# A change to a kernel

A Trainium2 kernel in Tile. Each change is traced through the code before it is run; then its result is given, and at the end why.

## The inputs

The reference program's inputs, by name, type and shape:

~~~text
x: float32 [64, 64, 512]
cond_1024: float32 [64, 256]
L0_cond_W3: float32 [256, 512]
L0_cond_b3: float32 [512]
L0_cond_W2: float32 [512, 512]
L0_cond_b2: float32 [512]
L0_ffn_W_base: float32 [512, 512]
L0_ffn_b_base: float32 [512]
L0_ffn_A_s: float32 [512, 16]
L0_ffn_B_s: float32 [16, 512]
L0_ffn_A_r: float32 [6, 512, 16]
L0_ffn_B_r: float32 [6, 16, 512]
L0_ffn_W_router: float32 [512, 6]
L0_ffn_b_router: float32 [6]
~~~

## The kernel

This version passes the check below.

~~~python
from contextlib import ExitStack
from types import SimpleNamespace
import concourse.bass as bass
import concourse.tile as tile
from concourse import mybir
from concourse.bass import ts
from concourse.masks import make_identity
from concourse._compat import with_exitstack
F32 = mybir.dt.float32
AF = mybir.ActivationFunctionType
ALU = mybir.AluOpType
AX = mybir.AxisListType
PSUM = bass.MemoryType.PSUM
P = 128
B, N, D, Q = 64, 64, 512, 256
E, R, TOP_K = 6, 16, 2
T = B * N
TB = 512
NB = T // (2 * TB)
BB = 2 * TB // N
NH = N // 2
NS = TB // P
NC = D // P
KH = NC // 2
DH = D // 2
NQ = Q // P
CHUNKS = (0, 2, 1, 3)
R2 = TB // 2
G = E + 1
GR = G * R
HC = GR + E
GB = GR + 1
@with_exitstack
def adaln_ffn(ctx: ExitStack, tc: tile.TileContext, xa, x0, x1, head, w3, w2, wb, a, bcat, bb, br, outT):
    nc = tc.nc
    const = ctx.enter_context(tc.tile_pool(name="const", bufs=1))
    xpool = ctx.enter_context(tc.tile_pool(name="x", bufs=3))
    mid = ctx.enter_context(tc.tile_pool(name="mid", bufs=1))
    tmp = ctx.enter_context(tc.tile_pool(name="tmp", bufs=1))
    small = ctx.enter_context(tc.tile_pool(name="small", bufs=1))
    ps_p = ctx.enter_context(tc.tile_pool(name="ps_p", bufs=6, space=PSUM))
    ps_h = ctx.enter_context(tc.tile_pool(name="ps_h", bufs=1, space=PSUM))
    xs, vs, ss = {}, {}, {}
    pair_tags = ("u", "u22", "u21", "u12")
    def temps(name):
        return {n: tmp.tile([P, KH, TB], F32, tag=n, name=f"{n}_{name}") for n in pair_tags}
    def load_x(k):
        xs[k] = xpool.tile([P, NC, 2, TB], F32, tag="x", name=f"x_{k}")
        for c in CHUNKS:
            nc.sync.dma_start(xs[k][:, c].rearrange("p h t -> p (h t)"), x1[k, c])
    def first_rows(c):
        return xs[0][:, c].rearrange("p (g h n) -> p g h n", g=2 if c else 4, h=2)
    def loaded(src, shape, name):
        t = const.tile(shape, F32, tag=name, name=name)
        nc.sync.dma_start(t, src)
        return t
    def load_weight(src, name):
        t = const.tile([P, NC, D], F32, tag=name, name=name)
        for c in range(NC):
            nc.sync.dma_start(t[:, c, :], src[ts(c, P), :])
        return t
    NH0 = NQ * B + 2 * NC
    head_sb = const.tile([P, NH0 + NQ * P], F32, tag="head_sb", name="head_sb")
    cond_sb = head_sb[:, : NQ * B].rearrange("p (c b) -> p c b", c=NQ)
    b3_sb, b2_sb = (head_sb[:, NQ * B + n * NC : NQ * B + (n + 1) * NC] for n in range(2))
    w3_sb = const.tile([P, NC - 1, NQ, P], F32, tag="w3_sb", name="w3_sb")
    w3_of = [head_sb[:, NH0:].rearrange("p (c f) -> p c f", c=NQ)] + [w3_sb[:, f] for f in range(NC - 1)]
    w2_sb = const.tile([P, NC, D], F32, tag="w2_sb", name="w2_sb")
    xs[0] = xpool.tile([P, NC, 2 * TB], F32, tag="x", name="x_0")
    ones = nc.const_aps.tensor(1.0, (P, TB), mybir.dt.bfloat16)
    scratch = const.tile([P, 1], F32, tag="scratch", name="scratch")
    def load_x0(c, g):
        nc.sync.dma_start(xs[0][:, c, ts(g, TB)], x0[2 * c + g - 1])
    def load_xa(n):
        nc.sync.dma_start(xs[0][:, 0, ts(n, TB // 2)], xa[n])
    def load_w2(c):
        nc.sync.dma_start(w2_sb[:, c, :], w2[ts(c, P), :])
    nc.sync.dma_start(head_sb, head)
    nc.scalar.activation(scratch, ones[:, :1], AF.Relu)
    load_xa(0)
    load_w2(0)
    load_xa(1)
    nc.sync.dma_start(w3_sb, w3)
    for c in range(1, NC):
        load_x0(c, 0)
        load_w2(c)
        load_x0(c - 1, 1)
    load_x0(NC - 1, 1)
    a_sb = loaded(a, [P, NC, HC], "a_sb")
    br_sb = loaded(br.partition_broadcast(P), [P, E], "br_sb")
    wb_sb = load_weight(wb, "wb_sb")
    bcat_sb = const.tile([GB, D], F32, tag="bcat_sb", name="bcat_sb")
    nc.sync.dma_start(bcat_sb[:GR], bcat)
    load_x(1)
    nc.sync.dma_start(bcat_sb[GR:], bb)
    ident = const.tile([P, P], F32, tag="ident", name="ident")
    make_identity(nc, ident)
    tri = const.tile([P, E, E], F32, tag="tri", name="tri")
    nc.gpsimd.memset(tri, 0.0)
    for e in range(1, E):
        nc.gpsimd.memset(tri[:, e, :e], 1.0)
    def weight_sums(w, name):
        b11, b12 = w[:, :KH, :DH], w[:, :KH, DH:]
        b21, b22 = w[:, KH:, :DH], w[:, KH:, DH:]
        all_t = const.tile([P, 4, KH, DH], F32, tag=name, name=name)
        t = [all_t[:, i] for i in range(4)]
        steps = [
            lambda: nc.vector.tensor_tensor(t[0], b12, b11, ALU.subtract),
            lambda: nc.vector.tensor_tensor(t[1], b22, t[0], ALU.subtract),
            lambda: nc.vector.tensor_tensor(t[2], b22, b12, ALU.subtract),
            lambda: nc.vector.tensor_tensor(t[3], b21, t[1], ALU.subtract),
        ]
        return {1: b11, 2: b21, 3: b22, 4: t[3], 5: t[0], 6: t[1], 7: t[2], "sums": all_t}, steps
    def inner_weight_side(it, b, engine=nc.vector):
        return [
            lambda: engine.tensor_tensor(it[:, 0], b(0, 1), b(0, 0), ALU.subtract),
            lambda: engine.tensor_tensor(it[:, 1], b(1, 1), it[:, 0], ALU.subtract),
            lambda: engine.tensor_tensor(it[:, 2], b(1, 1), b(0, 1), ALU.subtract),
            lambda: engine.tensor_tensor(it[:, 3], b(1, 0), it[:, 1], ALU.subtract),
        ]
    def inner_weights(w, t, groups):
        low = w.rearrange("p (o k) m -> p o k m", k=KH)
        place, steps = {}, []
        for it, outer, engine in groups:
            if outer == (1, 2):
                b = lambda c, m: low[:, :, c, ts(m, P)]
            elif outer == (3,):
                b = lambda c, m: t[3][:, c, ts(m, P)].unsqueeze(1)
            else:
                step = 3 // (len(outer) - 1)
                b = lambda c, m, step=step: t["sums"][:, ::step, c, ts(m, P)]
            place.update((o, (it, n)) for n, o in enumerate(outer))
            steps.append(inner_weight_side(it, b, engine))
        def side(o, n):
            b = {1: t[o][:, 0, :P], 2: t[o][:, 1, :P], 3: t[o][:, 1, P:]}
            it, i = place[o]
            return b[n] if n in b else it[:, {5: 0, 6: 1, 7: 2, 4: 3}[n], i]
        return side, steps
    def product(ps, i, j, w, s, start=True):
        for c in range(KH):
            nc.tensor.matmul(
                ps, w[i][:, c, ts(j, P)], s[i][:, c, :], start=start and c == 0, stop=c == KH - 1,
                skip_group_check=True,
            )
    q_sb = const.tile([P, NC, B], F32, tag="q_sb", name="q_sb")
    def idle(n):
        p = ps_p.tile([P, TB], F32, tag="pp", name="idle")
        for _ in range(n):
            nc.tensor.matmul(p, ones[:, :P], ones, start=True, stop=True)
    def embed(fs, name):
        pq = ps_h.tile([P, len(fs), B], F32, tag="ph", name=name)
        for n, f in enumerate(fs):
            for c in range(NQ):
                nc.tensor.matmul(
                    pq[:, n], w3_of[f][:, c], cond_sb[:, c, :], start=(c == 0), stop=(c == NQ - 1)
                )
        for n, f in enumerate(fs):
            nc.scalar.activation(q_sb[:, f, :], pq[:, n], AF.Relu, bias=b3_sb[:, f : f + 1])
    def modulate(k):
        vs[k] = v = xs[k]
        vsum = small.tile([P, NC, BB], F32, tag="vsum", name=f"vsum_{k}")
        nq = small.tile([P, NC, BB], F32, tag="nq", name=f"nq_{k}")
        def sums(c, half):
            bs = ts(half, BB // 2)
            xc = v[:, c].rearrange("p h (b n) -> p b h n", n=NH)[:, bs]
            q = q_sb[:, c, ts(k, BB)]
            if half == 0 and c == CHUNKS[0]:
                nc.vector.tensor_scalar(nq, q_sb[:, :, ts(k, BB)], float(N), None, ALU.mult)
            nc.vector.tensor_reduce(vsum[:, c, bs], xc, AX.XY, ALU.add)
            nc.vector.tensor_tensor(vsum[:, c, bs], vsum[:, c, bs], q[:, bs], ALU.mult)
        def batch(c, b):
            x = v[:, c, :, ts(b, NH)]
            nc.scalar.activation(x, x, AF.Identity, bias=vsum[:, c, b : b + 1], scale=nq[:, c, b : b + 1])
        return ({c: [lambda c=c, n=n: sums(c, n) for n in range(2)] for c in CHUNKS},
                {c: [lambda c=c, b=b: batch(c, b) for b in range(BB)] for c in CHUNKS})
    def batches_of(c, lo, hi):
        x = first_rows(c)
        n = BB // x.shape[1]
        x = x[:, lo // n, :, lo % n * NH : (lo % n + hi - lo) * NH]
        return x.rearrange("p h (b n) -> p h b n", n=NH)
    def batch_sums(vsum, c, lo, hi):
        n = min(hi - lo, BB // first_rows(c).shape[1])
        for b in range(lo, hi, n):
            xc = batches_of(c, b, b + n).rearrange("p h b n -> p b h n")
            nc.vector.tensor_reduce(vsum[:, c, b : b + n], xc, AX.XY, ALU.add)
    def modulate_group(v, vsum, c, lo, hi):
        nb = hi - lo
        batch_sums(vsum, c, lo, hi)
        xc = batches_of(c, lo, hi)
        vc = v[:, c, :, lo * NH : hi * NH].rearrange("p h (b n) -> p h b n", n=NH)
        sc = vsum[:, c, lo:hi]
        for h in range(2):
            nc.vector.scalar_tensor_tensor(
                vc[:, h], xc[:, h], float(N), sc.unsqueeze(2).to_broadcast([P, nb, NH]), ALU.mult, ALU.add
            )
        q = q_sb[:, c, lo:hi].unsqueeze(1).unsqueeze(3).to_broadcast([P, 2, nb, NH])
        nc.vector.tensor_tensor(vc, vc, q, ALU.mult)
    def modulate_scalar(v, vsum, nq, c, lo, hi):
        batch_sums(vsum, c, lo, hi)
        nc.vector.tensor_scalar(nq[:, c, lo:hi], q_sb[:, c, lo:hi], float(N), None, ALU.mult)
        nc.vector.tensor_tensor(vsum[:, c, lo:hi], vsum[:, c, lo:hi], q_sb[:, c, lo:hi], ALU.mult)
        for b in range(lo, hi):
            nc.scalar.activation(
                v[:, c, :, ts(b, NH)], batches_of(c, b, b + 1)[:, :, 0], AF.Identity,
                bias=vsum[:, c, b : b + 1], scale=nq[:, c, b : b + 1],
            )
    def row_sums(a, name, cols=slice(0, TB)):
        all_s = mid.tile([P, 4, KH, TB], F32, tag=name, name=name)
        s = [all_s[:, i, :, cols] for i in range(4)]
        a11, a12, a21, a22 = a[:, :KH, 0, cols], a[:, KH:, 0, cols], a[:, :KH, 1, cols], a[:, KH:, 1, cols]
        def steps(c=slice(0, KH), fourth=nc.vector):
            return [
                lambda: nc.vector.tensor_tensor(s[0][:, c], a21[:, c], a22[:, c], ALU.add),
                lambda: nc.vector.tensor_tensor(s[1][:, c], s[0][:, c], a11[:, c], ALU.subtract),
                lambda: nc.vector.tensor_tensor(s[2][:, c], a11[:, c], a21[:, c], ALU.subtract),
                lambda: fourth.tensor_tensor(s[3][:, c], a12[:, c], s[1][:, c], ALU.subtract),
            ]
        return {1: a11, 2: a12, 3: s[3], 4: a22, 5: s[0], 6: s[1], 7: s[2], "sums": all_s}, steps
    behind = []
    def fill(n):
        for _ in range(min(n, len(behind))):
            for step in behind.pop(0):
                step()
    def prepare(k, also=()):
        if k == NB:
            return
        sums, batches = modulate(k)
        made = []
        def row_step(c, n):
            if not made:
                ss[k], row_steps = row_sums(vs[k], "s")
                made.extend(row_steps(slice(c, c + 1)) for c in range(KH))
            made[c][n]()
        early, late = ([lambda c=c, n=n: row_step(c, n) for n in range(4)] for c in range(KH))
        c0, c1, c2, c3 = CHUNKS
        pairs = [batches[c][b : b + 2] for c in CHUNKS for b in range(0, BB, 2)]
        for places, steps in (((4, 4 if k == 1 else 5), sums[c1]), ((16, 16), sums[c2]), ((19, 20), sums[c3]),
                              ((25, 27, 29, 31), early)):
            for n, step in zip(places, steps):
                pairs[n].insert(0, step)
        for n, step in enumerate(also):
            pairs[n if n < 4 else 12 + n].append(step)
        behind.extend([step] for step in sums[c0])
        behind.extend(pairs)
        behind.extend([step] for step in late + prepare_inner(k))
    def inner_row_steps(to, a, engine=nc.vector):
        return [
            lambda: engine.tensor_tensor(to(0), a(0, 1), a(1, 1), ALU.add),
            lambda: engine.tensor_tensor(to(1), to(0), a(0, 0), ALU.subtract),
            lambda: engine.tensor_tensor(to(2), a(0, 0), a(0, 1), ALU.subtract),
            lambda: engine.tensor_tensor(to(3), a(1, 0), to(1), ALU.subtract),
        ]
    def prepare_inner(k):
        s = {}
        def places():
            s["sums"] = mid.tile([P, 4, 4, R2], F32, tag="inner_s", name=f"inner_s_{k}")
            s["first"] = mid.tile([P, 4, 1, R2], F32, tag="inner_s1", name=f"inner_s1_{k}")
        def late_places():
            s["two"] = mid.tile([P, 4, 1, R2], F32, tag="inner_s1", name=f"inner_two_{k}")
            late = mid.tile([P, 4, KH, TB], F32, tag="sy", name=f"inner_late_{k}").rearrange("p n k t -> p (n k t)")
            s["four"] = late[:, : 4 * R2].rearrange("p (n o t) -> p n o t", n=4, o=1)
            s["e3"] = late[:, 4 * R2 : 8 * R2].rearrange("p (j t) -> p j t", j=KH)
        steps = lambda g, a, engine=nc.vector: inner_row_steps(lambda n: s[g][:, n], a, engine)
        of = lambda h: lambda c, r: vs[k][:, KH + c, h, ts(r, R2)].unsqueeze(1)
        where = {1: ("first", 0), 2: ("two", 0), 4: ("four", 0), 5: ("sums", 0), 6: ("sums", 1), 7: ("sums", 2),
                 3: ("sums", 3)}
        def side(o, n):
            a = ss[k][o]
            direct = {1: a[:, 0, :R2], 2: a[:, 1, :R2], 4: a[:, 1, R2:]}
            if n in direct:
                return direct[n]
            g, i = where[o]
            return s[g][:, {5: 0, 6: 1, 7: 2, 3: 3}[n], i]
        inner[k] = dict(s=side, e3=lambda: s["e3"], places=late_places,
                        late=steps("two", of(0), nc.gpsimd) + steps("four", of(1), nc.gpsimd))
        first = steps("first", lambda c, r: vs[k][:, c, 0, ts(r, R2)].unsqueeze(1))
        first.insert(0, places)
        return first + steps("sums", lambda c, r: ss[k]["sums"][:, :, c, ts(r, R2)])
    def relu(y, f, h, src, cols=slice(0, TB)):
        nc.scalar.activation(y[:, f, h, cols], src, AF.Relu, bias=b2_sb[:, f : f + 1])
    def first_mixed(y):
        vs[0] = v = xpool.tile([P, NC, 2, TB], F32, tag="x", name="v_0")
        vsum = small.tile([P, NC, BB], F32, tag="vsum", name="vsum_0")
        nq = small.tile([P, NC, BB], F32, tag="nq", name="nq_0")
        half, cols = BB // 2, BB // 2 * NH
        other = slice(cols, TB)
        s, s_steps = row_sums(v, "s", other)
        def part(p, c, f, lo, hi):
            nc.tensor.matmul(
                p[:, :, lo * NH : hi * NH], w2_sb[:, c, ts(f, P)], v[:, c, :, lo * NH : hi * NH],
                start=(c == 0 and lo == 0), stop=(c == NC - 1), skip_group_check=True,
            )
        def without_sums(c):
            for j in range(KH):
                nc.tensor.matmul(
                    px[:, j], w2_sb[:, c, ts(j, P)], v[:, c, 0, other],
                    start=(c == 0 and j == 0), stop=(c % KH == KH - 1),
                    skip_group_check=True,
                )
        idle(8)
        embed([0], "pq0")
        idle(2)
        p0 = [ps_p.tile([P, 2, cols], F32, tag="pp", name=f"py_{f}") for f in range(NC)]
        px = ps_p.tile([P, KH, cols], F32, tag="pp", name="yx_0")
        p1 = mid.tile([P, 4, 1, R2], F32, tag="inner_s1", name="p1_0").rearrange("p n o t -> p (n o t)")
        p1 = p1[:, : KH * cols].rearrange("p (j t) -> p j t", j=KH)
        for c in range(NC):
            pieces = ((0, half // 2), (half // 2, half)) if c == 0 else ((0, half),)
            for lo, hi in pieces:
                modulate_group(v, vsum, c, lo, hi)
                for f in range(NC):
                    part(p0[f], c, f, lo, hi)
                if c == 0 and lo == 0:
                    embed(range(1, NC), "pq")
            if c > 0:
                modulate_scalar(v, vsum, nq, c - 1, half, BB)
            if c == KH:
                for n in range(KH):
                    without_sums(n)
        nc.scalar.copy(p1, px)
        modulate_scalar(v, vsum, nq, NC - 1, half, BB)
        for f in range(NC):
            nc.scalar.activation(y[:, f, :, :cols], p0[f], AF.Relu, bias=b2_sb[:, f : f + 1])
        for c in range(KH, NC):
            without_sums(c)
        load_x(2)
        for step in t2_steps + inner_steps[:4] + s_steps():
            step()
        prepare(1, tb_steps + inner_steps[4:])
        fill(1)
        pairs = temps(0)
        for j in range(KH):
            relu(y, j, 0, px[:, j], other)
        banks = [ps_p.tile([P, KH, cols], F32, tag="pp", name=f"y{n}_0") for n in "ywz"]
        for j in range(KH):
            f1, f2 = j, KH + j
            temp = lambda n: pairs[n][:, j, :cols]
            py, pw, pz = (p[:, j] for p in banks)
            u, r, r1, r2 = temp("u"), temp("u22"), temp("u21"), temp("u12")
            product(py, 6, j, t2, s, start=j == 0)
            nc.vector.tensor_tensor(u, py, p1[:, j], ALU.add)
            product(pw, 5, j, t2, s, start=j == 0)
            nc.vector.tensor_tensor(r, pw, u, ALU.add)
            product(pz, 7, j, t2, s, start=j == 0)
            nc.vector.tensor_tensor(r, pz, r, ALU.add)
            relu(y, f2, 1, r, other)
            fill(1)
            product(pw, 3, j, t2, s, start=False)
            nc.vector.tensor_tensor(r2, pw, u, ALU.add)
            relu(y, f2, 0, r2, other)
            fill(1)
            product(pz, 4, j, t2, s, start=False)
            nc.vector.tensor_tensor(r1, pz, u, ALU.add)
            relu(y, f1, 1, r1, other)
            fill(1)
    def first_inner(k, y):
        order = (1, 5, 6, 7, 2, 3, 4)
        prepare(k + 1)
        t_side, s_side = inner_t, inner[k]["s"]
        inner[k]["places"]()
        pairs, e3 = temps(k), inner[k]["e3"]()
        p1, p5, u, v7 = (pairs[n] for n in ("u", "u22", "u21", "u12"))
        plus = {1: None, 5: None, 6: p1, 7: u, 2: p1, 3: e3, 4: v7}
        out = {1: p1, 5: p5, 6: u, 7: v7, 2: p1, 3: e3, 4: v7}
        lo, hi = slice(0, TB // 2), slice(TB // 2, TB)
        bank = {}
        add = lambda o, a, b: nc.vector.tensor_tensor(o, a, b, ALU.add)
        def open_banks(t):
            for n in "ab":
                bank[n, t] = ps_p.tile([P, TB], F32, tag="pp", name=f"i{n}_{k}_{t}")
        def q(n, t):
            o = order[t]
            b, cols = {1: ("a", lo), 2: ("a", lo), 5: ("a", hi), 3: ("a", hi), 6: ("b", lo), 7: ("b", hi), 4: ("b", hi)}[n]
            nc.tensor.matmul(
                bank[b, t][:, cols], t_side(o, n), s_side(o, n), start=n == 1, stop=True,
                skip_group_check=True,
            )
        def seed_y(t):
            nc.scalar.copy(bank["b", t][:, lo], bank["a", t][:, lo])
        def seed_z(t):
            nc.scalar.copy(bank["b", t][:, hi], bank["b", t][:, lo])
        def take_w5(t):
            o = order[t]
            r, w5 = out[o][:, 1, hi], bank["a", t][:, hi]
            if plus[o] is None:
                nc.scalar.copy(r, w5)
            else:
                add(r, w5, plus[o][:, 1, hi])
        def take_u(t):
            o = order[t]
            c, y = out[o][:, 1, lo], bank["b", t][:, lo]
            if plus[o] is None:
                nc.scalar.copy(c, y)
            else:
                add(c, y, plus[o][:, 1, lo])
        def take_22(t):
            r = out[order[t]][:, 1, hi]
            add(r, bank["b", t][:, hi], r)
        def take_1(t):
            o = order[t]
            a, c, e = bank["a", t], out[o], plus[o]
            if e is c:
                add(c[:, :, lo], a.rearrange("p (j t) -> p j t", j=KH), c[:, :, lo])
                return
            if e is None:
                nc.scalar.copy(c[:, 0, lo], a[:, lo])
            else:
                add(c[:, 0, lo], a[:, lo], e[:, 0, lo])
            add(c[:, 1, lo], a[:, hi], c[:, 1, lo])
        def take_21(t):
            o = order[t]
            c, z, e = out[o][:, 0, hi], bank["b", t][:, hi], plus[o]
            if e is None:
                nc.scalar.copy(c, z)
            else:
                add(c, z, e[:, 0, hi])
        def relus(c, f, h, cols=slice(0, TB), js=range(KH)):
            for j in js:
                relu(y, f + j, h, c[:, j, cols], cols)
        open_banks(0)
        open_banks(1)
        for t in range(2):
            q(1, t)
            q(5, t)
            seed_y(t)
            take_w5(t)
        q(2, 0)
        q(6, 0)
        take_u(0)
        seed_z(0)
        q(3, 0)
        q(6, 1)
        take_u(1)
        seed_z(1)
        q(7, 0)
        take_22(0)
        q(2, 1)
        for step in inner[k]["late"]:
            step()
        fill(2)
        for t in range(2, 7):
            open_banks(t)
            take_1(t - 2)
            q(1, t)
            q(5, t)
            seed_y(t)
            q(4, t - 2)
            take_21(t - 2)
            q(7, t - 1)
            take_22(t - 1)
            if t > 2:
                take_u(t - 1)
            take_w5(t)
            fill(1)
            q(3, t - 1)
            q(6, t)
            seed_z(t)
            if t > 2:
                q(2, t - 1)
            if order[t - 2] == 6:
                for cols in (hi, lo):
                    nc.gpsimd.tensor_tensor(e3[:, :, cols], u[:, :, cols], p5[:, :, cols], ALU.add)
            if order[t - 2] == 7:
                for cols in (lo, hi):
                    nc.gpsimd.tensor_tensor(p5[:, :, cols], v7[:, :, cols], p5[:, :, cols], ALU.add)
            if order[t - 2] == 2:
                relus(p1, 0, 0)
            fill(2 if t in (4, 5) else 1)
        take_1(5)
        relus(e3, KH, 0, lo)
        q(4, 5)
        take_21(5)
        relus(e3, KH, 0, hi)
        q(7, 6)
        take_22(6)
        take_u(6)
        relus(p5, KH, 1)
        q(3, 6)
        q(2, 6)
        take_1(6)
        relus(v7, 0, 1, lo)
        def rest():
            q(4, 6)
            take_21(6)
            relus(v7, 0, 1, hi)
        return rest
    w = const.tile([P, 2 * NS, G], F32, tag="w", name="w")
    nc.gpsimd.memset(w[:, :, 0:1], 1.0)
    hw = const.tile([P, 2 * NS, GB], F32, tag="hw", name="hw")
    nc.gpsimd.memset(hw[:, :, GR:], 1.0)
    def weigh(k, ph):
        nc.vector.tensor_tensor(
            hw[:, :, :GR].rearrange("p s (g r) -> p s g r", r=R),
            ph[:, :, :GR].rearrange("p s (g r) -> p s g r", r=R),
            w.unsqueeze(3).to_broadcast([P, 2 * NS, G, R]),
            ALU.mult,
        )
    def turn(k):
        pt = ps_h.tile([P, 2 * NS, P], F32, tag="ph", name=f"pt_{k}")
        hwT = small.tile([P, 2, TB], F32, tag="hwT", name=f"hwT_{k}")
        for s in range(2 * NS):
            nc.tensor.transpose(pt[:GB, s, :], hw[:, s, :], ident)
        for h in range(2):
            nc.scalar.copy(hwT[:GB, h], pt[:GB, ts(h, NS)].rearrange("p s t -> p (s t)"))
        return hwT
    def difference(k, hwT):
        hwd = small.tile([P, TB], F32, tag="hwd", name=f"hwd_{k}")
        nc.gpsimd.tensor_tensor(hwd[:GB], hwT[:GB, 0], hwT[:GB, 1], ALU.subtract)
        return hwd
    def gate(k, ph, between=()):
        between = list(between)
        def others():
            if between:
                between.pop(0)()
        shape = [P, 2 * NS, E]
        lg = small.tile(shape, F32, tag="lg", name=f"lg_{k}")
        nc.vector.tensor_tensor(
            lg, ph[:, :, GR:HC], br_sb.unsqueeze(1).to_broadcast(shape), ALU.add
        )
        mx = small.tile([P, 2 * NS], F32, tag="mx", name=f"mx_{k}")
        nc.vector.tensor_reduce(mx, lg, AX.X, ALU.max)
        nc.vector.tensor_tensor(lg, lg, mx.unsqueeze(2).to_broadcast(shape), ALU.subtract)
        g = small.tile(shape, F32, tag="g", name=f"g_{k}")
        nc.scalar.activation(g, lg, AF.Exp)
        others()
        sm = small.tile([P, 2 * NS], F32, tag="sm", name=f"sm_{k}")
        nc.vector.tensor_reduce(sm, g, AX.X, ALU.add)
        rs = small.tile([P, 2 * NS], F32, tag="rs", name=f"rs_{k}")
        nc.vector.reciprocal(rs, sm)
        nc.vector.tensor_tensor(g, g, rs.unsqueeze(2).to_broadcast(shape), ALU.mult)
        pair = [P, 2 * NS, E, E]
        gj = g.unsqueeze(2).to_broadcast(pair)
        ge = g.unsqueeze(3).to_broadcast(pair)
        gt = small.tile(pair, F32, tag="gt", name=f"gt_{k}")
        eq = small.tile(pair, F32, tag="eq", name=f"eq_{k}")
        nc.vector.tensor_tensor(eq, gj, ge, ALU.is_equal)
        others()
        nc.vector.tensor_tensor(gt, gj, ge, ALU.is_gt)
        nc.vector.tensor_tensor(eq, eq, tri.unsqueeze(1).to_broadcast(pair), ALU.mult)
        nc.vector.tensor_tensor(gt, gt, eq, ALU.add)
        others()
        rank = small.tile(shape, F32, tag="rank", name=f"rank_{k}")
        nc.vector.tensor_reduce(rank, gt, AX.X, ALU.add)
        nc.vector.scalar_tensor_tensor(w[:, :, 1:G], rank, float(TOP_K), g, ALU.is_lt, ALU.mult)
    def load_rows(k):
        res = {}
        for n, (f, h) in zip(pair_tags[2:3] + pair_tags[:2] + pair_tags[3:], ((1, 0), (1, 1), (0, 0), (0, 1))):
            res[f, h] = tmp.tile([P, KH, TB], F32, tag=n, name=f"x{n}_{k}")
            nc.sync.dma_start(
                res[f, h], x1[k, f * KH : (f + 1) * KH, :, ts(h, TB)].rearrange("c p t -> p c t")
            )
        return res
    def two_products(k, y, res):
        parts = mid.tile([P, 4, KH, TB], F32, tag="s", name=f"parts_{k}")
        plain = mid.tile([P, 4, 4, R2], F32, tag="inner_s", name=f"inner_y_{k}")
        p1, p2 = parts[:, 0], parts[:, 1]
        operand = {1: y[:, :KH, 0], 2: y[:, KH:, 0]}
        s_side, sums_of = row_places(plain, lambda o: operand[o], {o: (o - 1, (0, 1, 2, 3)) for o in (1, 2)})
        tools = inner_tools(k, "h", (1, 2), low_side, s_side, {1: None, 2: None}, {1: p1, 2: p2})
        for o in (1, 2):
            for step in sums_of(o, lambda c, r, o=o: operand[o][:, c, ts(r, R2)], nc.gpsimd):
                step()
        def first_part():
            tools.open_banks(0)
            tools.q(1, 0)
            tools.q(5, 0)
            tools.seed_y(0)
            tools.take_w5(0)
        def second_part():
            tools.q(6, 0)
            tools.seed_z(0)
            tools.take_u(0)
        def third_part(ph):
            tools.open_banks(1)
            tools.q(1, 1)
            tools.q(5, 1)
            tools.seed_y(1)
            def first():
                tools.q(7, 0)
                tools.q(3, 0)
                tools.q(6, 1)
                tools.seed_z(1)
                tools.q(2, 0)
                tools.take_11(0)
                tools.take_w5(1)
                tools.take_u(1)
                tools.take_22(0)
            gate(k, ph, (first, lambda: tools.take_12(0)))
            tools.q(4, 0)
            tools.take_21(0)
            tools.q(7, 1)
            tools.take_22(1)
            tools.q(3, 1)
            tools.q(2, 1)
        def fourth_part():
            tools.q(4, 1)
            tools.take_21(1)
            tools.add(res[0, 0], res[0, 0], p2, nc.gpsimd)
        return {6: first_part, 7: second_part, "gate": third_part, "end": fourth_part, "p1": p1,
                "one": lambda: tools.take_1(1)}
    def second(k, y, ph, res, two=None):
        sy = sys_[k]
        ps = {}
        def bank(name, j):
            ps[name, j] = ps_p.tile([P, TB], F32, tag="pp", name=f"o{name}_{k}_{j}")
            return ps[name, j]
        def prod(i, j, name, start=True):
            product(bank(name, j) if start else ps[name, j], i, j, tb, sy, start=start)
        def seed(name, source, j):
            nc.scalar.copy(bank(name, j), ps[source, j])
        def row(f, h):
            return res[f // KH, h][:, f % KH]
        def with_x(name, j, f, h):
            t = row(f, h)
            nc.vector.tensor_tensor(t, ps[name, j], t, ALU.add)
            return t
        def routed(name, j, f, hw):
            nc.tensor.matmul(
                ps[name, j], bcat_sb[:, ts(f, P)], hw, start=False, stop=True, skip_group_check=True
            )
        def finish(name, j, f, h):
            nc.sync.dma_start(outT[k, f, h], with_x(name, j, f, h))
        def leave(p, f, h, add):
            nc.vector.tensor_tensor(add, p, add, ALU.add)
            nc.sync.dma_start(outT[k, f, h], add)
        places = list(range(9, 0, -1))
        most = {9: 4, 8: 5, 7: 6}
        def share():
            n = places.pop(0)
            left = len(behind) - 13
            fill(min(left, most.get(n, 6)) if left > 0 else -(-len(behind) // n))
        u12, u22 = {}, {}
        if two:
            copy_in = lambda name, j, source: nc.scalar.copy(bank(name, j), source)
            two["gate"](ph)
            weigh(k, ph)
            two["one"]()
            for j in range(KH):
                copy_in("y", j, two["p1"][:, j])
                prod(6, j, "y", start=False)
            two["end"]()
            for j in range(KH):
                seed("z", "y", j)
                u12[j] = with_x("y", j, KH + j, 0)
                share()
            prod(7, 0, "z", start=False)
            u22[0] = with_x("z", 0, KH, 1)
            hwT = turn(k)
            prod(7, 1, "z", start=False)
            u22[1] = with_x("z", 1, KH + 1, 1)
            for j in range(KH):
                copy_in("x", j, two["p1"][:, j])
        else:
            gate(k, ph)
            prod(1, 0, "x")
            seed("y", "x", 0)
            prod(1, 1, "x")
            seed("y", "x", 1)
            prod(6, 0, "y", start=False)
            seed("z", "y", 0)
            prod(2, 0, "x", start=False)
            weigh(k, ph)
            u12[0] = with_x("y", 0, KH, 0)
            share()
            prod(7, 0, "z", start=False)
            u22[0] = with_x("z", 0, KH, 1)
            prod(6, 1, "y", start=False)
            seed("z", "y", 1)
            u12[1] = with_x("y", 1, KH + 1, 0)
            share()
            prod(2, 1, "x", start=False)
            prod(7, 1, "z", start=False)
            u22[1] = with_x("z", 1, KH + 1, 1)
            hwT = turn(k)
        hwd = difference(k, hwT)
        for step in beside[k]:
            step()
        share()
        prod(4, 0, "z", start=False)
        prod(5, 0, "w")
        share()
        routed("x", 0, 0, hwT[:GB, 0])
        finish("x", 0, 0, 0)
        routed("z", 0, 0, hwT[:GB, 1])
        finish("z", 0, 0, 1)
        routed("w", 0, KH, hwT[:GB, 1])
        leave(ps["w", 0], KH, 1, u22[0])
        share()
        prod(5, 1, "w")
        routed("w", 1, KH + 1, hwT[:GB, 1])
        leave(ps["w", 1], KH + 1, 1, u22[1])
        share()
        routed("x", 1, 1, hwT[:GB, 0])
        finish("x", 1, 1, 0)
        share()
        prod(4, 1, "z", start=False)
        routed("z", 1, 1, hwT[:GB, 1])
        finish("z", 1, 1, 1)
        share()
        prod(3, 0, "w", start=False)
        routed("w", 0, KH, hwd[:GB])
        leave(ps["w", 0], KH, 0, u12[0])
        share()
        prod(3, 1, "w", start=False)
        routed("w", 1, KH + 1, hwd[:GB])
        leave(ps["w", 1], KH + 1, 0, u12[1])
    def inner_tools(k, name, order, t_side, s_side, plus, out, passed_on=lambda t, j, cols: None):
        lo, hi = slice(0, R2), slice(R2, TB)
        bank = {}
        add = lambda o, a, b, engine=nc.vector: engine.tensor_tensor(o, a, b, ALU.add)
        def open_banks(t):
            for n in "ab":
                bank[n, t] = ps_p.tile([P, TB], F32, tag="pp", name=f"{name}{n}_{k}_{t}")
        def accumulate(p, w, s, start=False):
            nc.tensor.matmul(p, w, s, start=start, stop=True, skip_group_check=True)
        def q(n, t):
            o = order[t]
            b, cols = {1: ("a", lo), 2: ("a", lo), 5: ("a", hi), 3: ("a", hi), 6: ("b", lo), 7: ("b", hi), 4: ("b", hi)}[n]
            accumulate(bank[b, t][:, cols], t_side(o, n), s_side(o, n), n == 1)
        def seed_y(t):
            nc.scalar.copy(bank["b", t][:, lo], bank["a", t][:, lo])
        def seed_z(t):
            nc.scalar.copy(bank["b", t][:, hi], bank["b", t][:, lo])
        def take(t, src, at, j, cols):
            c, e = out[order[t]][:, j, cols], plus[order[t]]
            if e is None:
                nc.scalar.copy(c, src[:, at])
            else:
                add(c, src[:, at], e[:, j, cols])
        take_w5 = lambda t: take(t, bank["a", t], hi, 1, hi)
        take_u = lambda t: take(t, bank["b", t], lo, 1, lo)
        def take_22(t):
            r = out[order[t]][:, 1, hi]
            add(r, bank["b", t][:, hi], r)
            passed_on(t, 1, hi)
        def take_11(t):
            take(t, bank["a", t], lo, 0, lo)
        def take_12(t):
            c = out[order[t]][:, 1, lo]
            add(c, bank["a", t][:, hi], c)
        def take_1(t):
            c = out[order[t]]
            if plus[order[t]] is c:
                add(c[:, :, lo], bank["a", t].rearrange("p (j t) -> p j t", j=KH), c[:, :, lo])
            else:
                take_11(t)
                take_12(t)
            passed_on(t, slice(0, KH), lo)
        def take_21(t):
            take(t, bank["b", t], hi, 0, hi)
            passed_on(t, 0, hi)
        return SimpleNamespace(**locals())
    def row_places(tile, operand, place):
        def side(o, n):
            a = operand(o)
            direct = {1: a[:, 0, :R2], 2: a[:, 1, :R2], 4: a[:, 1, R2:]}
            if n in direct:
                return direct[n]
            i, at = place[o]
            return tile[:, at[{5: 0, 6: 1, 7: 2, 3: 3}[n]], i]
        def steps(o, a, engine=nc.vector):
            i, at = place[o]
            return inner_row_steps(lambda n: tile[:, at[n], i], a, engine)
        return side, steps
    def second_inner(k, y, res):
        order = (1, 2, 5, 4, 3)
        lo, hi = slice(0, R2), slice(R2, TB)
        plain = xpool.tile([P, NC, 2, TB], F32, tag="x", name="inner_y").rearrange("p c h t -> p (c h t)")
        plain = plain.rearrange("p (n o t) -> p n o t", n=4, o=4)
        parts = mid.tile([P, 4, KH, TB], F32, tag="s", name=f"parts_{k}")
        p1, p5 = (parts[:, n] for n in range(2))
        x11, x12, x21, x22 = res[0, 0], res[1, 0], res[0, 1], res[1, 1]
        sy, hws = {}, {}
        in_turn = (0, 1, 2, 3)
        s_side, sums_of = row_places(
            plain, lambda o: sy[o], {1: (0, in_turn), 2: (1, in_turn), 5: (1, (3, 1, 2, 0)), 4: (2, in_turn), 3: (3, in_turn)}
        )
        plus = {1: None, 2: x11, 5: None, 4: x21, 3: x12}
        out = {1: p1, 2: x11, 5: p5, 4: x21, 3: x12}
        def passed_on(t, j, cols):
            o = order[t]
            if o == 5:
                add(x12[:, j, cols], x12[:, j, cols], p5[:, j, cols])
                add(x22[:, j, cols], x22[:, j, cols], p5[:, j, cols], nc.gpsimd)
            if o in (5, 4, 3):
                f, h, t = {5: (KH, 1, x22), 4: (0, 1, x21), 3: (KH, 0, x12)}[o]
                j = slice(j, j + 1) if isinstance(j, int) else j
                queue = nc.scalar if o == 3 and cols == hi else nc.sync
                queue.dma_start(
                    outT[k, f + j.start : f + j.stop, h, :, cols].rearrange("f p t -> p f t"), t[:, j, cols]
                )
        tools = inner_tools(k, "j", order, wide["t"], s_side, plus, out, passed_on)
        add, bank, accumulate, open_banks = tools.add, tools.bank, tools.accumulate, tools.open_banks
        q, seed_y, seed_z = tools.q, tools.seed_y, tools.seed_z
        take_w5, take_u, take_22, take_1, take_21 = (
            tools.take_w5, tools.take_u, tools.take_22, tools.take_1, tools.take_21
        )
        def run(steps):
            for step in steps:
                step()
        of_y = lambda f, h: lambda c, r: y[:, f + c, h, ts(r, R2)]
        run(sums_of(1, of_y(0, 0), nc.gpsimd))
        def row_side():
            run(sums_of(2, of_y(KH, 0)))
            got, steps = row_sums(y, "sy")
            sy.update(got)
            steps = steps(fourth=nc.gpsimd)
            run(steps[:3])
            fourth.extend(steps[3:])
        def late_sums():
            of_s = lambda o: lambda c, r: sy[o][:, c, ts(r, R2)]
            run(sums_of(5, of_s(5), nc.gpsimd))
            run(sums_of(4, of_y(KH, 1), nc.gpsimd))
            run(fourth)
            run(sums_of(3, of_s(3), nc.gpsimd))
        fourth = []
        routed_of = {5: ("second", KH), 4: ("second", 0), 3: ("less", KH)}
        def routed(t, n):
            if order[t] not in routed_of:
                return
            name, f = routed_of[order[t]]
            hw = hws[name]
            w = [bcat_sb[:, ts(f + j, P)] for j in range(KH)]
            if n == 1:
                for j, cols in ((1, hi), (0, lo)):
                    accumulate(bank["a", t][:, cols], w[j], hw[:, lo])
            elif n == 22:
                accumulate(bank["b", t][:, hi], w[1], hw[:, hi])
            else:
                accumulate(bank["b", t][:, hi], bcat_d[:, f // KH], hw[:, hi])
        def first_part():
            open_banks(0)
            q(1, 0)
            q(5, 0)
            seed_y(0)
            take_w5(0)
        def second_part():
            q(6, 0)
            seed_z(0)
            take_u(0)
        def leave(f, h, t):
            for j in range(KH):
                nc.sync.dma_start(outT[k, f + j, h], t[:, j])
        def seed(j, name, source):
            bank[name, j] = ps_p.tile([P, TB], F32, tag="pp", name=f"o{name}_{k}_{j}")
            nc.scalar.copy(bank[name, j], source)
        def main_part(ph):
            open_banks(1)
            q(1, 1)
            q(5, 1)
            seed_y(1)
            def first():
                q(7, 0)
                q(3, 0)
                q(6, 1)
                seed_z(1)
                q(2, 0)
                tools.take_11(0)
                take_w5(1)
                take_22(0)
            gate(k, ph, (first, lambda: tools.take_12(0)))
            q(4, 0)
            take_21(0)
            q(7, 1)
            take_22(1)
            take_u(1)
            q(3, 1)
            q(2, 1)
            weigh(k, ph)
            late_sums()
            take_1(1)
            for j in range(KH):
                seed(j, "y", p1[:, j])
                product(bank["y", j], 6, j, tb, sy, start=False)
            q(4, 1)
            take_21(1)
            for j in range(KH):
                seed(j, "z", bank["y", j])
                add(x12[:, j], bank["y", j], x12[:, j])
            product(bank["z", 0], 7, 0, tb, sy, start=False)
            hwT = turn(k)
            hws["second"] = hwT[:GB, 1]
            product(bank["z", 1], 7, 1, tb, sy, start=False)
            for j in range(KH):
                for x in (x21, x22):
                    add(x[:, j], bank["z", j], x[:, j])
            add(x11, x11, p1, nc.gpsimd)
            hws["less"] = difference(k, hwT)[:GB]
            for t in (2, 3):
                open_banks(t)
                q(1, t)
                q(5, t)
                seed_y(t)
                take_w5(t)
            pr = ps_h.tile([P, 2 * NS, P], F32, tag="ph", name=f"pr_{k}")
            pr = pr.rearrange("p (j s) t -> p j (s t)", j=KH)
            for j in range(KH):
                accumulate(pr[:, j], bcat_sb[:, ts(j, P)], hwT[:GB, 0], True)
            add(x11, pr, x11)
            leave(0, 0, x11)
            q(2, 2)
            q(6, 2)
            take_u(2)
            seed_z(2)
            q(3, 2)
            routed(2, 1)
            q(6, 3)
            take_u(3)
            seed_z(3)
            q(7, 2)
            routed(2, 22)
            take_22(2)
            q(2, 3)
            take_1(2)
            open_banks(4)
            q(1, 4)
            q(5, 4)
            seed_y(4)
            q(4, 2)
            routed(2, 4)
            take_21(2)
            q(7, 3)
            routed(3, 22)
            take_22(3)
            take_w5(4)
            q(3, 3)
            q(6, 4)
            seed_z(4)
            routed(3, 1)
            take_1(3)
            q(4, 3)
            routed(3, 4)
            take_21(3)
            q(7, 4)
            routed(4, 22)
            take_22(4)
            take_u(4)
            q(3, 4)
            q(2, 4)
            routed(4, 1)
            take_1(4)
            q(4, 4)
            routed(4, 4)
            take_21(4)
        return {"sums": row_side, 6: first_part, 7: second_part, "all": main_part}
    sys_, inner = {}, {}
    t2, t2_steps = weight_sums(w2_sb, "t2")
    tb, tb_steps = weight_sums(wb_sb, "tb")
    all_t = const.tile([P, 4, 7, P], F32, tag="inner_t", name="inner_t")
    inner_t, inner_steps = inner_weights(
        w2_sb, t2, [(all_t[:, :, a:b], o, nc.vector) for a, b, o in ((0, 4, (5, 6, 7, 4)), (4, 6, (1, 2)), (6, 7, (3,)))]
    )
    inner_steps = sum(inner_steps, [])
    low_t = const.tile([P, 4, 2, P], F32, tag="low_t", name="low_t")
    low_side, low_steps = inner_weights(wb_sb, tb, [(low_t, (1, 2), nc.gpsimd)])
    wide = {}
    bcat_d = const.tile([GB, KH, P], F32, tag="bcat_d", name="bcat_d")
    bcat_pairs = bcat_sb.rearrange("p (f j m) -> p f j m", f=KH, j=KH)
    beside = {
        0: [lambda: nc.gpsimd.tensor_tensor(bcat_d, bcat_pairs[:, :, 0], bcat_pairs[:, :, 1], ALU.subtract)]
        + low_steps[0]
    }
    def wide_sums():
        place = xpool.tile([P, NC, 2, TB], F32, tag="x", name="inner_tb").rearrange("p c h t -> p (c h t)")
        place = place[:, : 12 * P].rearrange("p (n o m) -> p n o m", n=4, o=3)
        high, (beside[1], beside[2]) = inner_weights(
            wb_sb, tb, [(place[:, :, :2], (5, 4), nc.gpsimd), (place[:, :, 2:], (3,), nc.gpsimd)]
        )
        wide["t"] = lambda o, n: (low_side if o in (1, 2) else high)(o, n)
    for k in range(NB):
        y = mid.tile([P, NC, 2, TB], F32, tag="y", name=f"y_{k}")
        rest = None
        if k == 0:
            first_mixed(y)
        else:
            rest = first_inner(k, y)
        if k == 1:
            wide_sums()
        res = load_rows(k)
        if k == 0:
            load_x(3)
        ph = ps_h.tile([P, 2 * NS, P], F32, tag="ph", name=f"ph_{k}")
        groups = [(h, s) for h in range(2) for s in range(NS)]
        if not rest:
            groups.sort(key=lambda g: g[1] // KH)
        two = second_inner(k, y, res) if k == NB - 1 else two_products(k, y, res) if k else None
        for n, (h, s) in enumerate(groups):
            if rest and n == 2:
                rest()
                if "sums" in two:
                    two["sums"]()
            if two and n in two:
                if n == 6:
                    fill(4)
                two[n]()
            for c in range(NC):
                nc.tensor.matmul(
                    ph[:, h * NS + s, :HC], y[:, c, h, ts(s, P)], a_sb[:, c, :],
                    start=(c == 0), stop=(c == NC - 1),
                )
        if k == NB - 1:
            two["all"](ph)
            continue
        sys_[k], steps = row_sums(y, "sy")
        for step in steps():
            step()
        if not two:
            fill(9)
        second(k, y, ph, res, two)
def kernel(**inputs):
    import numpy as np
    import concourse.bacc as bacc
    from concourse.bass_utils import run_bass_kernel_spmd
    i = {n: np.asarray(v) for n, v in inputs.items()}
    chunked = lambda b: b.reshape(NC, P).T
    a = np.concatenate(
        [i["L0_ffn_A_s"], i["L0_ffn_A_r"].transpose(1, 0, 2).reshape(D, E * R), i["L0_ffn_W_router"]], axis=1
    )
    w3 = i["L0_cond_W3"].reshape(NQ, P, NC, P).transpose(1, 2, 0, 3)
    grouped = lambda g: i["x"][:BB].reshape(g, BB // g, 2, NH, D).transpose(4, 0, 2, 1, 3).reshape(NC, P, 2 * TB)
    xa = grouped(4)[0, :, :TB].reshape(P, 2, TB // 2).transpose(1, 0, 2)
    first = np.concatenate([grouped(4)[:1], grouped(2)[1:]])
    plain = i["x"].reshape(NB, BB, 2, NH, D).transpose(4, 0, 2, 1, 3).reshape(D, -1)
    host = {
        "xa": xa,
        "x0": first.reshape(NC, P, 2, TB).transpose(0, 2, 1, 3).reshape(2 * NC, P, TB)[1:],
        "x1": plain.reshape(NC, P, NB, 2 * TB).transpose(2, 0, 1, 3),
        "head": np.concatenate(
            [i["cond_1024"].T.reshape(NQ, P, B).transpose(1, 0, 2).reshape(P, NQ * B)]
            + [chunked(i[n]) for n in ("L0_cond_b3", "L0_cond_b2")]
            + [w3[:, 0].reshape(P, NQ * P)], axis=1
        ),
        "w3": w3[:, 1:],
        "w2": i["L0_cond_W2"],
        "wb": i["L0_ffn_W_base"],
        "a": a.reshape(NC, P, HC).transpose(1, 0, 2),
        "bcat": np.concatenate([i["L0_ffn_B_s"], i["L0_ffn_B_r"].reshape(E * R, D)], axis=0),
        "bb": i["L0_ffn_b_base"].reshape(1, D),
        "br": i["L0_ffn_b_router"],
    }
    nc = bacc.Bacc("TRN2", target_bir_lowering=False, num_devices=1)
    arrays, args = {}, []
    for name, v in host.items():
        v = np.ascontiguousarray(v)
        arrays[f"in_{name}_dram"] = v
        args.append(
            nc.dram_tensor(f"in_{name}_dram", v.shape, mybir.dt.from_np(v.dtype), kind="ExternalInput").ap()
        )
    args.append(nc.dram_tensor("out_dram", (NB, NC, 2, P, TB), F32, kind="ExternalOutput").ap())
    with tile.TileContext(nc) as tc, tc.manual_schedule():
        adaln_ffn(tc, *args)
    r = run_bass_kernel_spmd(nc, [arrays], core_ids=[0])
    out = r.results[0]["out_dram"].reshape(NB, NC, 2, P, BB, NH).transpose(0, 4, 2, 5, 1, 3)
    return np.ascontiguousarray(out).reshape(B, N, D)
~~~

## The check

Each version is built for the chip and then run in the instruction-level simulator with its race detector on. The run must end, and the outputs must be finite and agree with the reference within bounds. A version can fail by a data race, a semaphore race, a deadlock, NaN or inf, wrong values, a read of memory that it has not written, or a refusal by the build. The simulator fills memory that was never written with NaN and refuses most reads of bytes that still belong to an earlier tile. Tile gives a tile its slot at its first write; tiles of one tag take their slots in the order in which the code first writes them, while other ready work may be reordered; a deadlock over slots is found when the kernel is built.

## Change 1, to the kernel above

~~~diff
--- before.py
+++ after.py
@@ -167,7 +167,8 @@
             if half == 0 and c == CHUNKS[0]:
                 nc.vector.tensor_scalar(nq, q_sb[:, :, ts(k, BB)], float(N), None, ALU.mult)
             nc.vector.tensor_reduce(vsum[:, c, bs], xc, AX.XY, ALU.add)
-            nc.vector.tensor_tensor(vsum[:, c, bs], vsum[:, c, bs], q[:, bs], ALU.mult)
+            if half:
+                nc.vector.tensor_tensor(vsum[:, c], vsum[:, c], q, ALU.mult)
         def batch(c, b):
             x = v[:, c, :, ts(b, NH)]
             nc.scalar.activation(x, x, AF.Identity, bias=vsum[:, c, b : b + 1], scale=nq[:, c, b : b + 1])
@@ -236,7 +237,7 @@
         pairs = [batches[c][b : b + 2] for c in CHUNKS for b in range(0, BB, 2)]
         for places, steps in (((4, 4 if k == 1 else 5), sums[c1]), ((16, 16), sums[c2]), ((19, 20), sums[c3]),
                               ((25, 27, 29, 31), early)):
-            for n, step in zip(places, steps):
+            for n, step in reversed(list(zip(places, steps))):
                 pairs[n].insert(0, step)
         for n, step in enumerate(also):
             pairs[n if n < 4 else 12 + n].append(step)
@@ -583,17 +584,19 @@
                 tools.q(2, 0)
                 tools.take_11(0)
                 tools.take_w5(1)
-                tools.take_u(1)
                 tools.take_22(0)
             gate(k, ph, (first, lambda: tools.take_12(0)))
             tools.q(4, 0)
             tools.take_21(0)
             tools.q(7, 1)
             tools.take_22(1)
+            tools.take_u(1)
             tools.q(3, 1)
             tools.q(2, 1)
-        def fourth_part():
+        def fourth_part(seeds):
+            seeds[0]()
             tools.q(4, 1)
+            seeds[1]()
             tools.take_21(1)
             tools.add(res[0, 0], res[0, 0], p2, nc.gpsimd)
         return {6: first_part, 7: second_part, "gate": third_part, "end": fourth_part, "p1": p1,
@@ -638,18 +641,18 @@
             for j in range(KH):
                 copy_in("y", j, two["p1"][:, j])
                 prod(6, j, "y", start=False)
-            two["end"]()
+            two["end"]([lambda j=j: seed("z", "y", j) for j in range(KH)])
             for j in range(KH):
-                seed("z", "y", j)
                 u12[j] = with_x("y", j, KH + j, 0)
-                share()
+            share()
             prod(7, 0, "z", start=False)
             u22[0] = with_x("z", 0, KH, 1)
             hwT = turn(k)
+            for j in range(KH):
+                copy_in("x", j, two["p1"][:, j])
             prod(7, 1, "z", start=False)
             u22[1] = with_x("z", 1, KH + 1, 1)
-            for j in range(KH):
-                copy_in("x", j, two["p1"][:, j])
+            share()
         else:
             gate(k, ph)
             prod(1, 0, "x")
~~~

### Trace

1. The diff, hunk by hunk.
 - `sums(c, half)`: the per-half multiply of `vsum[:, c, bs]` by `q[:, bs]` becomes one multiply over `vsum[:, c]`, `[P, 16]`, at `half == 1`.
 - `prepare`: insertion into `pairs[n]` runs in reversed order.
 - `two_products`: `take_u(1)` moves out of `first()` to after `take_22(1)`. It touches PSUM bank b1, columns lo, and `p2[:, 1, lo]` (pool `mid`, tag `s`).
 - `fourth_part(seeds)`: the seeding copies of z0 and z1 (tag `pp`) now surround `q(4, 1)`.
 - `second`, branch `two`: the seeds leave the loop, one `share()` moves after `u22[1]`, and the `x` copies precede `prod(7, 1, "z")`.

2. Constants: T=4096, NB=4, BB=16, NC=4, KH=2. `pairs` has 4 x 8 = 32 entries: 0-7 chunk 0, 8-15 chunk 2, 16-23 chunk 1, 24-31 chunk 3. `behind` holds 2 `sums` entries, 32 pairs, 4 late row steps and 1+4+4 inner steps, 47 in all.

3. Does every multiply follow both reductions? The half-1 call reduces `vsum[:, c, 8:16]` and then multiplies all 16, so half 0 must already have run. Chunk 0: `behind.extend([step] for step in sums[c0])` puts half 0 in entry 0 and half 1 in entry 1. Chunk 2 with k=1 has places (4, 4). The old loop inserted half 0 at the front and then half 1 in front of it, so half 1 ran first. That order would now multiply unwritten bytes. The new loop visits (4, half 1) and then (4, half 0), giving `[half0, half1, ...]`. Chunk 1 at (16, 16) comes out the same way on every k. Chunk 2 for k=2,3 has places 4 and 5, chunk 3 has 19 and 20; distinct lists keep half 0 first. The reversal therefore supplies the required order.

4. Could a batch read an unmultiplied sum? Chunk 2's batches begin at pair 8, after 4 or 5. Chunk 1's begin in pair 16, behind the two steps inserted at its front. Chunk 3's begin at 24, after 20. Chunk 0's begin after entries 0 and 1. Each `batch` overwrites x in place, and every reduction of its chunk is earlier. `nq` is still written in the first call, half 0 of chunk 0. Chunk 0 may have half 0 run by `fill(1)` in `first_mixed` and half 1 much later, but nothing between reads `vsum_1`.

5. Are shape and engine legal? `vsum[:, c]` and `q_sb[:, c, ts(k, BB)]` are both `[P, 16]` F32 in SBUF on VectorE, starting at partition 0. The write over its own first input is elementwise over identical addresses. The reductions just before are on the same engine, and the Trainium skill's page on VectorE warns that its DRAIN does not protect such a read. The dependency is between accesses of the tile `vsum`, which Tile tracks and covers by semaphores. Closed.

6. Does reversal disturb the `early` row steps? Places 25, 27, 29, 31 are four different lists, so n=0..3 still run in that order. `made` is filled at run time by n=0. These steps use chunks 0 and 2, modulated by pair 15. No place occurs in two tuples, so nothing else swaps.

7. `take_u(1)` copies b1 lo to `p2[:, 1, lo]`, as `plus[2]` is None. Is b1 lo unchanged at the new place? It is written by `seed_y(1)` and `q(6, 1)`; `seed_z(1)`, `q(7, 1)` and `q(4, 1)` write only hi. The value is the same. The next reader of `p2[:, 1, lo]` is `take_12(1)` inside `two["one"]()`, after the gate and `weigh`. Removing it from `first()` exposes no reader: `take_22(1)` reads b1 hi and `p2[:, 1, hi]`, the latter written by `take_w5(1)`, which stays earlier.

8. Can `take_22(1)` on VectorE and `take_u(1)` on ScalarE collide in b1? The Trainium skill's page on PSUM makes even two reads of one bank x quadrant by two engines a collision. Both name the same tile, and Tile serializes any same-bank pair of two engines within a tensor. The following `q(3, 1)` writes a1, another bank.

9. The seeds: is y complete, and are slots free? The loop `copy_in("y", j, ...)` with `prod(6, j, "y", start=False)` finishes for both j before `two["end"]`. So `seed("z", "y", j)` reads finished y0 and y1, and `ps["y", j]` exists. `lambda j=j` binds each j. Slots of tag `pp`, six: at z0 the live tiles are b1, y0, y1, and z0 makes four; z1 makes five. a0 ended at `take_12(0)`, b0 at `take_21(0)`, a1 at `take_1(1)`, all earlier lines. Then `take_21(1)` releases b1. No first write waits on a later line.

10. x0 and x1 now come before `prod(7, 1, "z")`. By then y0 and y1 have had their last reads in `with_x("y", ...)`, and b1 is gone; z0, z1, x0, x1 make four live. w0 makes five. w1 comes after `finish("x", 0, ...)` and `finish("z", 0, ...)`. The ScalarE copies follow those of `turn(k)` in its queue, whose transposes precede `prod(7, 1)` on TensorE, so no circle forms.

11. Do the seeds land on set written-bits? The PSUM page says ScalarE writes do not set them, and a matmul without `first_mm` overwrites where they are clear. z and x must therefore inherit banks with all 512 columns set. Every previous kind of `pp` tile leaves that: `idle` starts over all 512; a-banks get `q(1)` on lo (start) and `q(5)` on hi; products start over all 512; `part` covers both halves over its two pieces; `px` covers j=0 and 1. b-banks and the seeded y, z and x never clear. A freed slot is never in mid-group, so any free choice is sound, and `prod(7, j, "z", start=False)` adds to the seed.

12. Count of `share()`: `places` has 9 entries. Branch `two` calls it once after the loop, once after `u22[1]`, then 7 times below: 9, so no pop from an empty list and the last call still empties `behind`. Branch `else` is untouched, also 9.

13. Could a moved fill take tag `s` (one slot) while `parts_k` is still read? `p1` is last read by the x copies. Entry 27 (pair 25) makes the first write of the next `s`. For k=1, fills before `second` total 2+5+7+4=18. The first share takes 4 (22), the second 5 (27, entries 0 to 26), and the third reaches entry 27, after `difference`. Now only 22 entries precede the x copies, where 27 did before. For k=2 the counts are equal. `p2` ends in `fourth_part`, earlier still. Tag `inner_s` is reached only by the last 13 entries.

14. Is p1 final at the earlier x copies? Its writers `take_w5(0)`, `take_u(0)`, `take_22(0)`, `take_11(0)`, `take_12(0)` and `take_21(0)` are all in or before `third_part`. Only reads remain.

15. Weighing: no fault found. The riskiest new access is the full-width `nc.vector.tensor_tensor(vsum[:, c], vsum[:, c], q, ALU.mult)`, which needs half 0 first in shared places 4 and 16. It is closed by `for n, step in reversed(list(zip(places, steps)))`. Second is z seeded while b1 is live, closed by the count of five slots out of six. The forecast is a pass.

Verdict before the run: it passes the check (chance of passing: 95 in 100).

### Result

The version passed the check.

## Why change 1 passed

A near version read memory that it had not written, or went out of bounds:

~~~text
RuntimeError: Attempt to read data for sbuf tensor vsum_1_290 (id: 33) accessed memory that's potentially conflicting with
  - vsum_0_140 (line 284, id: 28)
~~~

From that version to this one:

~~~diff
--- before.py
+++ after.py
@@ -238,5 +238,5 @@
         for places, steps in (((4, 4 if k == 1 else 5), sums[c1]), ((16, 16), sums[c2]), ((19, 20), sums[c3]),
                               ((25, 27, 29, 31), early)):
-            for n, step in zip(places, steps):
+            for n, step in reversed(list(zip(places, steps))):
                 pairs[n].insert(0, step)
         for n, step in enumerate(also):
~~~

The new multiply `nc.vector.tensor_tensor(vsum[:, c], vsum[:, c], q, ALU.mult)` reads all 16 sums at `half == 1`, so half 0 must have reduced its 8 first. The old code multiplied only `vsum[:, c, bs]`, which made either order sound.

`pairs[n].insert(0, step)` puts the later insertion in front. With shared places, `(4, 4)` at k=1 and `(16, 16)` at every k, the plain `zip` runs half 1 first. `reversed(list(zip(places, steps)))` inserts half 1 and then puts half 0 before it. Where places differ, reversal changes no order.

The near version lacks only that reversal. Its message says that a read for `vsum_1` meets bytes of `vsum_0`; pool `small` has `bufs=1`, so both tiles use one slot. Likely this is chunk 2 at pair 4, the first shared place: half 1 reads columns 0 to 7 of that chunk before half 0 writes them. The message names tiles, not the chunk. The deciding rule comes from the code (front insertion) and the message (bytes of an earlier tile).

The moved seeds also hold: with b1, y0 and y1 live, z0 and z1 make five of six `pp` slots.

On a chip. No chip run of this version is shown, and a pass in the simulator leaves that open.

The trace in hindsight. The forecast was right. Step 3 decided it: it found that the plain order at (4, 4) "would now multiply unwritten bytes", which the near version's run bears out. The result also shows that the build found no deadlock over the slots of steps 9 and 10, and it settles, for the simulator, the later `take_u(1)` of steps 7 and 8. Step 4 is false in "half 1 much later": after the `fill(1)` that runs half 0, the next `fill(1)` comes in the j=0 trip of the same function, after the first `relu(y, f2, 1, r, other)`. Its conclusion stands, since no entry lies between the two. Step 11 is false in "products start over all 512" for the three banks of `first_mixed`: there `product(py, 6, j, t2, s, start=j == 0)` and its fellows write 256 columns for each j, and only j=0 starts. Its conclusion stands, since the j=1 products set the bits of the other 256 columns. The counts 47, 18, 22, 27 and 9 recount correctly. No step rested on left-out lines.

To carry over. When a per-half operation is widened to the whole range at the last half, trace how the steps enter their queue: repeated `insert(0, step)` at one shared place reverses them, so the wide read can come before the first half's write.
